# A change to a kernel

A Trainium2 kernel in Tile. Each change is traced through the code before it is run; then its result is given, and at the end why.

## The inputs

From the reference program:

~~~python
kernel_name = 'mk_gnn_ffn_d1_gnn_r8_61fc6c'
~~~

The reference program's inputs, by name, type and shape:

~~~text
x: float32 [384, 1024]
src: int32 [12288]
dst: int32 [12288]
edge_type_5: int32 [12288]
L0_gnn_edge_type_weights: float32 [4]
L0_gnn_wq: float32 [1024, 1024]
L0_gnn_bq: float32 [1024]
L0_gnn_wk: float32 [1024, 1024]
L0_gnn_bk: float32 [1024]
L0_gnn_wv: float32 [1024, 1024]
L0_gnn_bv: float32 [1024]
L0_gnn_wiq: float32 [1024, 1024]
L0_gnn_biq: float32 [1024]
L0_gnn_wik: float32 [1024, 1024]
L0_gnn_bik: float32 [1024]
L0_gnn_wiv: float32 [1024, 1024]
L0_gnn_biv: float32 [1024]
L0_gnn_wo: float32 [1024, 1024]
L0_gnn_bo: float32 [1024]
L0_ffn_w1_w: float32 [512, 1024]
L0_ffn_w1_s: float32 [512]
L0_ffn_w2_w: float32 [512, 1024]
L0_ffn_w2_s: float32 [512]
L0_ffn_h1_w: float32 [512, 512]
L0_ffn_h1_s: float32 [512]
L0_ffn_h2_w: float32 [512, 512]
L0_ffn_h2_s: float32 [512]
L0_ffn_w3_w: float32 [1024, 512]
L0_ffn_w3_s: float32 [1024]
~~~

## The kernel

This version passes the check below. Parts that the changes do not touch are left out, as marked.

~~~python
# ... lines 1 to 4 stand in the diff
from concourse.masks import make_identity
from concourse._compat import with_exitstack
FP = mybir.dt.float32
FR = mybir.dt.float32r
BF = mybir.dt.bfloat16
HF = mybir.dt.float16
I32 = mybir.dt.int32
U16 = mybir.dt.uint16
AF = mybir.ActivationFunctionType
ALU = mybir.AluOpType
N = 384
F = 1024
FH = 512
E = 12288
H = 16
D = 64
P = 128
NT = N // P
KF = F // P
KH = FH // P
NCOL = E // P
# ... lines 26 to 33 stand in the diff
FAR = 1e30
BQ, BK, BV, BIQ, BIK, W1S, W2S, H1S, H2S = 0, 8, 16, 24, 32, 40, 44, 48, 52
NVEC = 56
@with_exitstack
def gnn_ffn_kernel(ctx: ExitStack, tc: tile.TileContext, x, edges, etw, vecs, rows,
                   wq, wiq, wk, wik, wv, wiv, wo, w1, w2, h1, h2, w3, out):
    nc = tc.nc
    const = ctx.enter_context(tc.tile_pool(name="const", bufs=1))
    wpool = ctx.enter_context(tc.tile_pool(name="weights", bufs=4))
    act = ctx.enter_context(tc.tile_pool(name="act", bufs=1))
    stage = ctx.enter_context(tc.tile_pool(name="stage", bufs=2))
    small = ctx.enter_context(tc.tile_pool(name="small", bufs=4))
    ps_mm = ctx.enter_context(tc.tile_pool(name="ps_mm", bufs=2, space=bass.MemoryType.PSUM))
    engines = mybir.EngineType
    order = ctx.enter_context(ExitStack())
    order.enter_context(tc.manual_schedule(
        engines={engines.SP, engines.Activation, engines.DVE, engines.PE}))
    xs = act.tile([P, NT, F], FP, name="xs")
    for queue, c in ((nc.sync, slice(0, FH)), (nc.scalar, slice(FH, F))):
        queue.dma_start(xs[:, 0, c], x[:P, c])
    for t in (1, 2):
        nc.sync.dma_start(xs[:, t, :], x[t * P:(t + 1) * P, :])
    ed = const.tile([P, 3, NCOL], I32, name="ed")
    nc.scalar.dma_start(ed, edges)
    wt = const.tile([P, 4], FP, name="wt")
    vec = const.tile([P, NVEC], FP, name="vec")
    row = const.tile([P, 2, F], FP, name="row")
    def load_small():
        nc.sync.dma_start(vec, vecs)
        nc.sync.dma_start(wt, bass.AP(tensor=etw.tensor, offset=etw.offset, ap=[[0, P], [1, 4]]))
    biv = const.tile([P, KF], FP, name="biv")
    def load_rows():
        nc.sync.dma_start(row, bass.AP(tensor=rows.tensor, offset=rows.offset + F,
                                       ap=[[0, P], [F, 2], [1, F]]))
# ... lines 68 to 80 stand in the diff
                    v[:, :, a:b], src[:, c0 + a:c0 + b].rearrange("(k p) n -> p k n", p=P)))
                if a == 0 and between:
                    between()
            views.append(v)
            at += k * n
        return views
    ident = const.tile([P, P], FP, name="ident")
    make_identity(nc, ident)
    eps = const.tile([P, 1], FP, name="eps")
# ... lines 90 to 98 stand in the diff
        if st is None:
            st = small.tile([P, 2, 6], FP, name="st")
            for i in range(2):
                statistics(t, st, i)
        mv = small.tile([P, 2], FP, name="mv")
        nc.vector.bn_aggr(mv, st.rearrange("p a b -> p (a b)"))
        sd = small.tile([P, 1], FP, name="sd")
        nc.scalar.activation(sd, mv[:, 1:2], AF.Sqrt, bias=eps, scale=1.0)
        rs = small.tile([P, 1], FP, name="rs")
        nc.vector.reciprocal(rs, sd)
        mr = small.tile([P, 1], FP, name="mr")
        nc.vector.scalar_tensor_tensor(mr, mv[:, 0:1], -1.0, rs, op0=ALU.mult, op1=ALU.mult)
        return mv, rs, mr
    def layernorm(t, xn, st=None):
        mv, rs, mr = moments(t, st)
        nc.vector.tensor_scalar(xn[:, :FH], xs[:, t, :FH], mv[:, 0:1], rs,
                                op0=ALU.subtract, op1=ALU.mult)
        nc.scalar.activation(xn[:, FH:], xs[:, t, FH:], AF.Identity, bias=mr, scale=rs)
    def matmul_T(w, src, o):
        nk = w.shape[1]
        ps = ps_mm.tile([P, 512], FP, tag="mm", name="ps")
        for k in range(nk):
            nc.tensor.matmul(ps[:, :N], lhsT=w[:, k, o * P:(o + 1) * P], rhs=src[:, k, :],
                             start=(k == 0), stop=(k == nk - 1))
        return ps[:, :N]
    def matmul_R(w, src, t):
        nk = w.shape[1]
        ps = ps_mm.tile([P, 512], FP, tag="mm", name="ps")
        for k in range(nk):
            nc.tensor.matmul(ps[:, :w.shape[2]], lhsT=src[:, k, t * P:(t + 1) * P], rhs=w[:, k, :],
                             start=(k == 0), stop=(k == nk - 1))
        return ps[:, :w.shape[2]]
    halves = lambda name, w: [(f"{name}{i}", [(w, i * FH, (i + 1) * FH)]) for i in range(2)]
    plan = (halves("wq", wq) + halves("wiq", wiq) + halves("wv", wv) + halves("wiv", wiv)
            + halves("wk", wk) + halves("wik", wik) + halves("wo", wo))
    ffn = [("w1", [(w1, 0, FH)]), ("w2", [(w2, 0, FH)]),
           ("h12", [(h1, 0, FH), (h2, 0, FH)]), ("w3", [(w3, 0, F)])]
    early = []
# ... lines 137 to 143 stand in the diff
    lows = const.tile([P, len(pieces)], FP, name="lows")
    def inspect(raws):
        for raw in raws:
            at = lows.shape[1] - len(pieces)
            w, i = pieces.pop(0)
            nc.sync.dma_start(raw, bass.AP(tensor=w.tensor, offset=w.offset + i * P * F,
                                           ap=[[F, P], [1, F]]))
            low = raw.bitcast(U16).rearrange("p (f two) -> p f two", two=2)[:, :, 0]
            nc.scalar.activation(junk, low, AF.Copy, accum_out=lows[:, at:at + 1])
    q2T = act.tile([P, KF, N], FP, name="q2T")
    xT = act.tile([P, KF, N], FP, tag="xT", name="xT")
    with tc.tile_pool(name="edge", bufs=1) as ep, tc.tile_pool(name="krow", bufs=2) as krp, \
# ... lines 156 to 164 stand in the diff
        spare = ep.tile([P, CHUNK], FP, name="spare")
        nc.gpsimd.iota(spare, pattern=[[P, CHUNK]], base=CELLS, channel_multiplier=1,
                       allow_small_or_imprecise_dtypes=True)
        later = jp.bitcast(FP)
        bare = ep.tile([P, NT, N], FP, name="bare")
        edf = ep.tile([P, 2, NCOL], FP, name="edf")
        key = ep.tile([P, NCOL], FP, name="key")
        keyr = ep.tile([NCOL, P], FP, name="keyr")
        sp = ep.tile([P, 4, 4], FP, name="sp")
        sts = [small.tile([P, 2, 6], FP, name="st") for _ in range(NT)]
        mvs, sds, rss, mrs, xn = {}, {}, {}, {}, {}
        wide, narrow = slice(0, FH), slice(FH, F)
# ... lines 177 to 180 left out
        def deviation(t):
            mvs[t] = small.tile([P, 2], FP, name="mv")
            nc.vector.bn_aggr(mvs[t], sts[t].rearrange("p a b -> p (a b)"))
            sds[t] = small.tile([P, 1], FP, name="sd")
            nc.scalar.activation(sds[t], mvs[t][:, 1:2], AF.Sqrt, bias=eps, scale=1.0)
        def scales(t):
            rss[t] = small.tile([P, 1], FP, name="rs")
            nc.vector.reciprocal(rss[t], sds[t])
            mrs[t] = small.tile([P, 1], FP, name="mr")
            nc.vector.scalar_tensor_tensor(mrs[t], mvs[t][:, 0:1], -1.0, rss[t],
                                           op0=ALU.mult, op1=ALU.mult)
            xn[t] = stage.tile([P, F], FP, tag="stage", name="xn")
        def normal(t):
            nc.vector.tensor_scalar(xn[t][:, wide], xs[:, t, wide], mvs[t][:, 0:1], rss[t],
                                    op0=ALU.subtract, op1=ALU.mult)
            nc.scalar.activation(xn[t][:, narrow], xs[:, t, narrow], AF.Identity, bias=mrs[t],
                                 scale=rss[t])
        pts = {}
        def turned(t):
            for g in range(2):
                pts[t, g] = ps_up.tile([P, 4, P], FP, tag="up", name="pt")
                for i in range(4):
                    k = 4 * g + i
                    nc.tensor.transpose(pts[t, g][:, i, :], xn[t][:, k * P:(k + 1) * P], ident)
        def evicted(t, g, copy):
            copy(xT[:, 4 * g:4 * g + 4, t * P:(t + 1) * P], pts.pop((t, g)))
        with tc.tile_pool(name="ps_up", bufs=5, space=bass.MemoryType.PSUM) as ps_up:
# ... lines 208 to 218 left out
            evicted(0, 0, nc.scalar.copy)
# ... lines 220 to 222 left out
            evicted(0, 1, nc.scalar.copy)
# ... lines 224 to 229 left out
            evicted(1, 0, nc.scalar.copy)
            nc.vector.scalar_tensor_tensor(key, edf[:, 0, :], float(N), edf[:, 1, :],
                                           op0=ALU.mult, op1=ALU.add)
            turned(2)
            kt = ps_mm.tile([P, 512], FP, tag="mm", name="kt")
            nc.tensor.transpose(kt[:NCOL, :P], key, ident)
            evicted(1, 1, nc.scalar.copy)
            evicted(2, 0, nc.vector.tensor_copy)
            evicted(2, 1, nc.scalar.copy)
            nc.vector.tensor_copy(keyr, kt[:NCOL, :P])
            nc.sync.dma_start(keyd, keyr)
        nc.vector.scalar_tensor_tensor(sp[:, 0, :], wt, -1.0, wt, op0=ALU.mult, op1=ALU.max)
# ... lines 242 to 251 stand in the diff
        val = ep.tile([P, NCOL], FP, name="val")
        def values():
            ty = ep.tile([P, NCOL], I32, name="ty")
            nc.vector.tensor_scalar(ty, ed[:, 2, :], 3.0, None, op0=ALU.add)
            ty3 = ep.tile([P, NCOL], I32, name="ty3")
# ... lines 257 to 263 stand in the diff
        def keys(c0):
            n = min(CHUNK + DEEP - 1, NCOL - c0)
            kr = krp.tile([P, CHUNK + DEEP - 1, P], FP, tag="kr", name="kr")
            src = keyd[c0:c0 + n, :]
            nc.sync.dma_start(kr[:, :n, :], bass.AP(tensor=src.tensor, offset=src.offset,
                                                    ap=[[0, P], [P, n], [1, P]]))
            return kr.rearrange("p c j -> p (c j)")
        def flight(c):
            return DEEP if c // 16 in DENSE else DEEP - 1
        def targets(c0, krf):
            for j in range(CHUNK):
# ... lines 275 to 277 left out
                nc.vector.scalar_tensor_tensor(jk[:, :w], krf[:, j * P:j * P + w], key[:, c:c + 1],
                                               later[:, :w], op0=ALU.is_equal, op1=ALU.mult,
                                               accum_out=cnt[:, c:c + 1])
            s = slice(c0, c0 + CHUNK)
            lost = krp.tile([P, CHUNK], FP, tag="lost", name="lost")
            nc.vector.scalar_tensor_tensor(lost, cnt[:, s], 0.0, spare, op0=ALU.is_gt, op1=ALU.mult)
            nc.vector.tensor_tensor(cell[:, s], key[:, s], lost, op=ALU.max)
        sent = []
        def after(ins, earlier):
            tc.add_manual_dep(ins, earlier.name, mybir.DependencyInfo(
                mybir.DependencyClass.Sync, mybir.DependencyReason.DATA), reason="table")
        def scatter(c0):
            for c in range(c0, c0 + CHUNK):
                i = nc.gpsimd.indirect_dma_start(
                    out=tab, in_=val[:, c:c + 1], in_offset=None,
                    out_offset=bass.IndirectOffsetOnAxis(ap=cell[:, c:c + 1], axis=0)).ins
                for other in sent[max(c - flight(c) + 1, 0):]:
                    tc.declare_no_dep(i, other, reason="no cell in common")
# ... lines 296 to 302 stand in the diff
            c0 = next(asked, None)
            if c0 is not None:
                krs.append(keys(c0))
        def chunk(more=True):
            c0 = len(sent)
            targets(c0, krs.pop(0))
            if c0 == 0:
                values()
            scatter(c0)
            if more:
                ask()
        ask()
        ask()
        nc.sync.dma_start(cells, bare)
        def project(src, name, bias):
            dst = act.tile([P, KF, N], FP, tag="t", name=name, bufs=2)
            for half in range(2):
                (w,) = queue.pop(0)
                for i in range(4):
                    o = 4 * half + i
                    ps = matmul_T(w, src, i)
                    nc.scalar.activation(dst[:, o, :], ps, AF.Identity, bias=bias[:, o:o + 1])
                prefetch()
            return dst
        def minus(to, a, b):
            nc.vector.tensor_tensor(to, a, b, op=ALU.subtract)
        def quarters(src, n):
            return [src[:, k:k + HK, r:r + n] for r in (0, n) for k in (0, HK)]
        def row_sums(src, n, **place):
            sums = act.tile([P, 4, HK, n], FP, name="sums", **place)
            s1, s2, s3, s4 = (sums[:, i] for i in range(4))
            a11, a12, a21, a22 = quarters(src, n)
            minus(s3, a11, a21)
            nc.vector.tensor_add(s1, a21, a22)
            minus(s2, s1, a11)
            minus(s4, a12, s2)
            return s1, s2, s3, s4
        def blocks(at=0):
            left, right = queue[at][0], queue[at + 1][0]
# ... lines 342 to 353 stand in the diff
                for k in range(HK):
                    nc.tensor.matmul(ps[o // 2][:, o % 2, :HN], lhsT=w[:, k, o * P:(o + 1) * P],
# ... lines 356 to 362 stand in the diff
            c11, c12, c21, c22 = (dst[:, o:o + HK, r:r + HN] for r, o in
                                  ((0, 0), (0, HK), (HN, 0), (HN, HK)))
            def plus(to, ps, more):
                for p in range(2):
                    o = slice(2 * p, 2 * p + 2)
                    nc.vector.tensor_add(to[:, o, :], ps[p], more[:, o, :])
            def finish(to, ps, more, column):
                for o in range(4):
                    nc.vector.scalar_tensor_tensor(
                        to[:, o, :], ps[o // 2][:, o % 2, :], bias[:, column + o:column + o + 1],
                        more[:, o, :], op0=ALU.add, op1=ALU.add)
            m1 = product(b11, a11)
# ... lines 375 to 383 stand in the diff
            m2 = product(b21, a12)
            beside[2]()
            finish(c11, m2, c11, 0)
            minus(b21, b21, b11)
            m5 = product(b12, s1)
            plus(c12, m5, c12)
            finish(c22, m5, c21, HK)
            beside[3]()
            finish(c12, product(b22, s4), c12, HK)
            finish(c21, product(b21, a22), c21, 0)
            for _ in range(2):
                queue.pop(0)
                prefetch()
# ... lines 397 to 404 stand in the diff
            ask()
            chunk(False)
            prefetch()
            ask()
            sums_x = row_sums(xT, HN, tag="k2T")
# ... lines 410 to 425 stand in the diff
            def product_R(steps):
                ps = ps_st.tile([P, 512], FP, tag="st", name="ps")
                for i, (x, w) in enumerate(steps):
                    nc.tensor.matmul(ps, lhsT=x, rhs=w, start=i == 0, stop=i == len(steps) - 1)
                return ps
            def block(x, w):
                return product_R([(x[:, k, :], w[:, k, :]) for k in range(HK)])
            def last_tile(half):
# ... lines 434 to 449 stand in the diff
            add(c21, m7, c12)
            add(c11, m2, c11)
            minus(b21, b21, b11)
# ... lines 453 to 470 stand in the diff
    k2T = act.tile([P, KF, N], FP, tag="k2T", name="k2T")
    ps_ff = ctx.enter_context(tc.tile_pool(name="ps_ff", bufs=4, space=bass.MemoryType.PSUM))
    late = ctx.enter_context(tc.tile_pool(name="late", bufs=1))
# ... lines 474 to 484 stand in the diff
            inspect([raw[:, i, :] for i in range(NT)])
        inspect([stage.tile([P, F], FP, tag="stage", name="raw") for _ in range(n)])
    with tc.tile_pool(name="attn", bufs=1) as ap, \
            tc.tile_pool(name="ps_pt", bufs=2, space=bass.MemoryType.PSUM) as ps_pt:
# ... lines 489 to 506 stand in the diff
            for j in range(2):
                sc = bank("sc")
                r = slice(j * D, (j + 1) * D)
                nc.tensor.matmul(sc[:, :N], lhsT=q2T[r, pair, t * P:(t + 1) * P],
                                 rhs=k2T[r, pair, :], start=True, stop=True)
                out.append(sc)
            return out
        def exponentials(u, scs):
            t = u % NT
            es[u] = []
            dens[u] = small.tile([P, 2], FP, name="den")
# ... lines 518 to 524 stand in the diff
                es[u].append(e)
        def normalised(u):
            rd = small.tile([P, 2], FP, name="rd")
            nc.vector.reciprocal(rd, dens.pop(u))
            for j, e in enumerate(es[u]):
                nc.vector.tensor_scalar(e, e, rd[:, j:j + 1], None, op0=ALU.mult)
        def transposed(u):
            pair, t = divmod(u, NT)
            out = []
            for j, e in enumerate(es.pop(u)):
                pt = ps_pt.tile([P, NT, P], FP, tag="pt", name="pp")
                for m in range(NT):
                    nc.tensor.transpose(pt[:, m, :], e[:, m * P:(m + 1) * P], ident)
                out.append((pTs[pair % 2][:, j * NT:(j + 1) * NT, t * P:(t + 1) * P], pt))
            return out
        def weighted(pair):
            av = ps_mm.tile([P, 512], FP, tag="mm", name="av")
            for m in range(NT):
                for j in range(2):
                    h = 2 * pair + j
                    nc.tensor.matmul(av[j * D:(j + 1) * D, :N], lhsT=v2[:, m, h * D:(h + 1) * D],
                                     rhs=pTs[pair % 2][:, j * NT + m, :],
                                     start=(m == 0), stop=(m == NT - 1))
            nc.scalar.activation(aT[:, pair, :], av[:, :N], AF.Identity,
                                 bias=biv[:, pair:pair + 1])
        units = H // 2 * NT
# ... lines 551 to 563 stand in the diff
            if s >= 2 and max(slots[s - 2]) >= NT * pairs + NT - 1:
                weighted(pairs)
                pairs += 1
            for i in range(2):
                if i < len(old):
                    pt = transposed(old[i])
                    nc.vector.tensor_copy(*pt[0])
                    nc.scalar.copy(*pt[1])
# ... lines 572 to 600 stand in the diff
    def remainder(lo, full, hi):
        nc.vector.tensor_tensor(lo, full, hi.bitcast(FP), op=ALU.subtract)
    def transpose_x2(t):
        for g in range(2):
            pt = ps_out.tile([P, 4, P], FP, tag="out", name="pt")
            for i in range(4):
                k = 4 * g + i
                nc.tensor.transpose(pt[:, i, :], xn[:, t, k * P:(k + 1) * P], ident)
# ... lines 609 to 646 stand in the diff
            for n, (w, x, k) in enumerate(todo):
                nc.tensor.matmul(ps[:, rows], lhsT=w[:, k, o * P:(o + 1) * P], rhs=x[:, k, rows],
                                 start=n == 0, stop=n == len(todo) - 1)
        def products(w, src):
            return [(w, src[i], k) for i in parts for k in range(w.shape[1])]
        def accumulate(groups, nk):
            for k in range(nk):
                for ps, operands in groups:
                    for i in parts:
                        l, r = operands(i, k)
                        nc.tensor.matmul(ps, lhsT=l, rhs=r, start=(i, k) == (0, 0),
                                         stop=(i, k) == (len(parts) - 1, nk - 1))
        taken = []
        def bank():
            taken.append(len(taken) % 3)
            if taken[-1] == 2:
                return ps_mm.tile([P, 512], FP, tag="mm", name="ps")
            return ps_ff.tile([P, 512], FP, tag="ff", name="ps")
        if not fast:
            plan.extend(ffn)
            for _ in ffn:
                prefetch()
            (w1s,), (w2s,), h12, (w3s,) = [queue.pop(0) for _ in ffn]
            transpose_x2(NT - 1)
            x2T = [act.tile([P, KF, N], FP, tag="xT", name="x2T")]
            nc.vector.tensor_add(x2T[0], x2[0].bitcast(FP), x2[1].bitcast(FP))
        else:
            (w1s,), (w2s,) = early
            h12, (w3s,) = [load_w(*p, rounded=True) for p in ffn[2:]]
            x2T = x2
        def hidden():
            a = act.tile([P, KF, N], FR if fast else FP, tag="t", name="g", bufs=2)
            return [a[:, i * KH:(i + 1) * KH, :] for i in parts]
# ... lines 680 to 682 left out
        if fast:
            two, one = slice(0, 2 * P), slice(2 * P, N)
            for n, (o, w) in enumerate(order_ff[:3]):
                if n == 2:
                    transpose_x2(NT - 1)
                ahead[o, id(w)] = bank()
                mm_T(ahead[o, id(w)], products(w, x2T), o, two)
        for o in range(KH):
            ps = []
            for w in (w1s, w2s):
                p = ahead.get((o, id(w)))
                if p is None:
                    p = bank()
                    mm_T(p, products(w, x2T), o, slice(0, N))
# ... lines 697 to 705 stand in the diff
                nc.scalar.copy(g[0][:, o, :], full)
                remainder(g[1][:, o, :], full, g[0][:, o, :])
        loaded = small.tile([P, 1], FP, name="loaded")
        nc.scalar.activation(loaded, eps, AF.Gelu)
        for w, s in zip(h12, (H1S, H2S)):
            g2 = hidden()
            for some in (range(3), range(3, KH)):
                ps = [(bank()[:, :N], lambda i, k, o=o: (w[:, k, o * P:(o + 1) * P], g[i][:, k, :]))
# ... lines 714 to 720 stand in the diff
                        remainder(g2[1][:, o, :], full, g2[0][:, o, :])
            g = g2
        y = act.tile([P, NT, F], FP, tag="t", name="y", bufs=2)
        half = FH // 2
        ends = [(t, a, a + FH) for t in range(NT) for a in (0, FH)][:-1]
        ends += [(NT - 1, FH, FH + half), (NT - 1, FH + half, F)]
        for some in (ends[:3], *([e] for e in ends[3:])):
            ps = [(bank()[:, :b - a], lambda i, k, t=t, a=a, b=b: (
                g[i][:, k, t * P:(t + 1) * P], w3s[:, k, a:b])) for t, a, b in some]
            accumulate(ps, KH)
            for (t, a, b), (p, _) in zip(some, ps):
                nc.vector.tensor_mul(y[:, t, a:b], p, row[:, 1, a:b])
                nc.vector.tensor_add(y[:, t, a:b], y[:, t, a:b], xs[:, t, a:b])
                nc.sync.dma_start(out[t * P:(t + 1) * P, a:b], y[:, t, a:b])
    with tc.If(low_bits == 0, preferred_fallthrough_block=True) as exact:
# ... lines 736 to 739 left out
def kernel(**inputs):
    import numpy as np
    import concourse.bacc as bacc
    from concourse.bass_utils import run_bass_kernel_spmd
    a = {k: np.asarray(v) for k, v in inputs.items()}
# ... lines 745 to 748 left out
    ins = {
        "x": np.ascontiguousarray(a["x"]),
        "edges": np.ascontiguousarray(np.stack(
            [a[n].reshape(NCOL, P).T for n in ("src", "dst", "edge_type_5")], axis=1)),
        "etw": np.ascontiguousarray(g("edge_type_weights")),
        "vecs": np.ascontiguousarray(np.concatenate(
            [col(g(n)) for n in ("bq", "bk", "bv", "biq", "bik")]
            + [col(f(n)) for n in ("w1_s", "w2_s", "h1_s", "h2_s")], axis=1)),
        "rows": np.ascontiguousarray(np.stack([g("biv"), g("bo"), f("w3_s")])),
        **{n: T(g(n)) for n in ("wq", "wiq", "wk", "wik", "wv", "wiv", "wo")},
# ... lines 759 to 761 left out
    args = [nc.dram_tensor(f"in_{n}", v.shape, mybir.dt.from_np(v.dtype), kind="ExternalInput").ap()
            for n, v in ins.items()]
    out = nc.dram_tensor("out", (N, F), FP, kind="ExternalOutput").ap()
    with tile.TileContext(nc) as tc:
        gnn_ffn_kernel(tc, *args, out)
    r = run_bass_kernel_spmd(nc, [{f"in_{n}": v for n, v in ins.items()}], core_ids=[0])
    return r.results[0]["out"]
~~~

## The check

Each version is built for the chip and then run in the instruction-level simulator with its race detector on. The run must end, and the outputs must be finite and agree with the reference within bounds. A version can fail by a data race, a semaphore race, a deadlock, NaN or inf, wrong values, a read of memory that it has not written, or a refusal by the build. The simulator fills memory that was never written with NaN and refuses most reads of bytes that still belong to an earlier tile. Tile gives a tile its slot at its first write; tiles of one tag take their slots in the order in which the code first writes them, while other ready work may be reordered; a deadlock over slots is found when the kernel is built. The race detector takes semaphore waits and drains, with what follows from them, as order. Queue order serves between TensorE's matmuls and transposes, except in the row-tile case below; on another engine it does not order a compute instruction's write after an earlier compute instruction's read, whatever the distance. It also counts as data races, when nothing orders them, two engines on one PSUM bank and 32-partition quadrant, reads included; two matmuls from different row tiles of one tiling mode into one bank and quadrant; and two Pool instructions in which different Q7 cores both read or both write the same 16 partitions, the cores being counted from each operand's start partition. A wait on an engine's compute instruction covers its earlier compute instructions. Most reads of SBUF or PSUM bytes last written under another tensor's name are refused, padding included.

## Change 1, to the kernel above

~~~diff
--- before.py
+++ after.py
@@ -1,4 +1,5 @@
 from contextlib import ExitStack
+from itertools import chain
 import concourse.bass as bass
 import concourse.tile as tile
 from concourse import mybir
@@ -26,8 +27,7 @@
 HN = N // 2
 HK = KF // 2
 DEEP = 3
-DENSE = (0, 1, 2, 4)
-AHEAD = 3
+DENSE = (0, 1, 2, 4, 5)
 CHUNK = 8
 CELLS = N * N
 EPS = 1e-5
@@ -68,13 +68,13 @@
         with nc.allow_non_contiguous_dma(reason="a number per feature"):
             nc.sync.dma_start(biv, bass.AP(tensor=rows.tensor, offset=rows.offset,
                                            ap=[[1, P], [P, KF]]))
-    def load_w(name, parts, rounded=False, between=None):
+    def load_w(name, parts, rounded=False, late=False, between=None):
         w = wpool.tile([P, 8 * FH], FR if rounded else FP, tag="w", name=name)
         views, at = [], 0
         for src, c0, c1 in parts:
             k, n = src.shape[0] // P, c1 - c0
             v = w[:, at:at + k * n].rearrange("p (k n) -> p k n", k=k)
-            queue = nc.gpsimd if rounded else nc.sync
+            queue = nc.gpsimd if rounded or late else nc.sync
             cuts = (0, n // 2, n) if between else (0, n)
             for a, b in zip(cuts, cuts[1:]):
                 tc.keep_in_program_order(queue.dma_start(
@@ -90,9 +90,8 @@
     nc.vector.memset(eps, EPS)
     ones = const.tile([P, 1], FP, name="ones")
     nc.vector.memset(ones, 1.0)
-    negw = const.tile([P, 4], FP, name="negw")
-    biks = const.tile([P, KF], FP, name="biks")
-    nmask = const.tile([P, NT, N], FP, name="nmask")
+    w8 = const.tile([P, 4], FP, name="w8")
+    mask = const.tile([P, NT, N], FP, name="mask")
     def statistics(t, st, i):
         nc.vector.bn_stats(st[:, i, :], xs[:, t, i * FH:(i + 1) * FH])
     def moments(t, st=None):
@@ -137,7 +136,8 @@
     queue = []
     def prefetch(between=None):
         if plan:
-            queue.append(load_w(*plan.pop(0), between=between))
+            name, parts = plan.pop(0)
+            queue.append(load_w(name, parts, late=name[:2] == "wo", between=between))
     prefetch(load_small)
     pieces = [(w, i) for w in (w1, w2, h1, h2, w3)
               for i in range(w.shape[0] * w.shape[1] // (P * F))]
@@ -156,9 +156,9 @@
             tc.tile_pool(name="table", bufs=1, space=bass.MemoryType.DRAM) as dram:
         tab = dram.tile([CELLS + CHUNK * P, 1], FP, name="tab")
         keyd = dram.tile([NCOL, P], FP, name="keyd")
-        nc.gpsimd.memset(nmask, 0.0)
+        nc.gpsimd.memset(mask, 0.0)
         for t in range(NT):
-            nc.gpsimd.affine_select(nmask[:, t, :], nmask[:, t, :], pattern=[[1, N]], base=-t * P,
+            nc.gpsimd.affine_select(mask[:, t, :], mask[:, t, :], pattern=[[1, N]], base=-t * P,
                                     channel_multiplier=-1, compare_op=ALU.not_equal, fill=1.0)
         jp = ep.tile([P, DEEP * P], I32, name="jp")
         nc.gpsimd.iota(jp, pattern=[[1, DEEP * P]], base=0, channel_multiplier=-1)
@@ -242,10 +242,10 @@
         nc.scalar.activation(sp[:, 1, :], sp[:, 0, :], AF.Exp, scale=-1.0)
         nc.scalar.activation(sp[:, 2, :], sp[:, 1, :], AF.Ln, bias=1.0, scale=1.0)
         nc.vector.tensor_scalar(later, jp, 0.0, None, op0=ALU.is_gt)
-        nc.vector.tensor_scalar(bare, nmask, 0.0, FAR, op0=ALU.is_equal, op1=ALU.mult)
+        nc.vector.tensor_scalar(bare, mask, 0.0, -8.0 * FAR, op0=ALU.is_equal, op1=ALU.mult)
         nc.vector.scalar_tensor_tensor(sp[:, 3, :], wt, 0.0, sp[:, 2, :], op0=ALU.max, op1=ALU.add)
-        nc.vector.tensor_scalar(negw, sp[:, 3, :], -1.0, None, op0=ALU.mult)
-        nc.vector.scalar_tensor_tensor(bare, nmask, negw[:, 3:4], bare, op0=ALU.mult, op1=ALU.add)
+        nc.vector.tensor_scalar(w8, sp[:, 3, :], 8.0, None, op0=ALU.mult)
+        nc.vector.scalar_tensor_tensor(bare, mask, w8[:, 3:4], bare, op0=ALU.mult, op1=ALU.add)
         cells = tab[:CELLS, 0].rearrange("(t p m) -> p t m", t=NT, p=P)
         cnt = ep.tile([P, NCOL], FP, name="cnt")
         cell = ep.tile([P, NCOL], I32, name="cell")
@@ -257,7 +257,7 @@
             nc.vector.tensor_single_scalar(ty3, ty, 3, op=ALU.bitwise_and)
             for j in range(4):
                 vj = ep.tile([P, NCOL], FP, tag="vj", name="vj")
-                nc.vector.tensor_scalar(vj if j else val, ty3, float(j), negw[:, j:j + 1],
+                nc.vector.tensor_scalar(vj if j else val, ty3, float(j), w8[:, j:j + 1],
                                         op0=ALU.is_equal, op1=ALU.mult)
                 if j:
                     nc.vector.tensor_add(val, val, vj)
@@ -296,7 +296,6 @@
                 for other in sent[max(c - DEEP, 0):max(c - flight(c) + 1, 0)]:
                     after(i, other)
                 sent.append(i)
-        nc.vector.tensor_scalar(biks, vec[:, BIK:BIK + KF], -0.125, None, op0=ALU.mult)
         krs = []
         asked = iter(range(0, NCOL, CHUNK))
         def ask():
@@ -342,12 +341,13 @@
             return left[:, :HK, :], right[:, :HK, :], left[:, HK:, :], right[:, HK:, :]
         def third(at=0):
             b11, b12, b21, b22 = blocks(at)
-            t3 = tp.tile([P, HK, FH], FP, tag="t3", name="t3")
-            minus(t3, b22, b12)
-            return t3
-        def first():
-            b11, b12, b21, b22 = blocks()
-            minus(b12, b12, b11)
+            minus(b12, b22, b12)
+        def paired(w, g):
+            w = w.rearrange("p k (g h c) -> p k g h c", h=2, c=P)[:, :, g]
+            return [w[:, k:k + HK, :, h] for k in (0, HK) for h in (0, 1)]
+        def paired_third(w):
+            b11, b12, b21, b22 = paired(w, slice(0, 2))
+            minus(b12, b22, b12)
         def product(w, x):
             ps = [ps_st.tile([P, 2, 256], FP, tag="st", name="ps") for _ in range(2)]
             for o in range(4):
@@ -356,7 +356,7 @@
                                      rhs=x[:, k, :], start=(o % 2, k) == (0, 0),
                                      stop=(o % 2, k) == (1, HK - 1))
             return [p[:, :, :HN] for p in ps]
-        def project_fast(src, sums, t3, dst, bias, beside):
+        def project_fast(src, sums, dst, bias, beside):
             b11, b12, b21, b22 = blocks()
             s1, s2, s3, s4 = sums
             a11, a12, a21, a22 = quarters(src, HN)
@@ -375,9 +375,10 @@
             for p in range(2):
                 nc.scalar.copy(c11[:, 2 * p:2 * p + 2, :], m1[p])
             beside[0]()
-            m7 = product(t3, s3)
-            nc.vector.tensor_add(b11, b11, t3)
+            m7 = product(b12, s3)
+            nc.vector.tensor_add(b11, b11, b12)
             beside[1]()
+            minus(b12, b22, b11)
             m6 = product(b11, s2)
             plus(c12, m6, c11)
             plus(c21, m7, c12)
@@ -397,8 +398,7 @@
             return dst
         nothing = lambda: None
         inputs = [*range(HK, KF), *range(HK)]
-        with tc.tile_pool(name="third", bufs=1) as tp, \
-                tc.tile_pool(name="ps_st", bufs=6, space=bass.MemoryType.PSUM) as ps_st:
+        with tc.tile_pool(name="ps_st", bufs=6, space=bass.MemoryType.PSUM) as ps_st:
             prefetch()
             chunk(False)
             prefetch()
@@ -410,16 +410,13 @@
             chunk()
             load_rows()
             qT = project(xT, "qT", vec[:, BQ:])
-            t3 = third()
-            first()
+            third()
             chunk()
             sums_q = row_sums(qT, HN, tag="v2")
-            t3s = []
-            project_fast(qT, sums_q, t3, q2T, vec[:, BIQ:],
-                         [chunk, chunk, chunk, lambda: t3s.append(third(2))])
+            project_fast(qT, sums_q, q2T, vec[:, BIQ:],
+                         [nothing, lambda: (chunk(), chunk()), chunk, lambda: third(2)])
             vT = act.tile([P, KF, N], FP, tag="t", name="vT", bufs=2)
-            project_fast(xT, sums_x, t3s.pop(), vT, vec[:, BV:],
-                         [first, chunk, chunk, lambda: (t3s.append(third(2)), chunk())])
+            project_fast(xT, sums_x, vT, vec[:, BV:], [nothing, chunk, chunk, chunk])
             v2 = act.tile([P, NT, F], FP, tag="v2", name="v2")
             (a11, a12, a21, a22), (b11, b12, b21, b22) = quarters(vT, P), blocks()
             c11, c12, c21, c22 = (v2[:, t, c:c + FH] for t in (0, 1) for c in (0, FH))
@@ -434,16 +431,16 @@
                 return product_R([(vT[:, k, 2 * P:], queue[half][0][:, k, :]) for k in inputs])
             def add(to, ps, more):
                 nc.vector.tensor_add(to, ps, more)
-            t3 = t3s.pop()
             nc.scalar.copy(c11, block(a11, b11))
             s1, s2, s3, s4 = row_sums(vT, P, tag="t", bufs=2)
+            chunk()
+            nc.scalar.copy(v2[:, 2, FH:], last_tile(1))
+            third()
+            chunk()
             nc.scalar.copy(v2[:, 2, :FH], last_tile(0))
-            chunk()
-            nc.vector.tensor_add(b11, b11, t3)
-            nc.scalar.copy(v2[:, 2, FH:], last_tile(1))
-            chunk()
+            nc.vector.tensor_add(b11, b11, b12)
+            m7 = block(s3, b12)
             minus(b12, b22, b11)
-            m7 = block(s3, t3)
             m6 = block(s2, b11)
             m2 = block(a12, b21)
             add(c12, m6, c11)
@@ -453,18 +450,18 @@
             m5 = block(s1, b12)
             add(c12, m5, c12)
             add(c22, m5, c21)
-            t3 = third(2)
+            third(2)
             add(c12, block(s4, b22), c12)
             add(c21, block(a22, b21), c21)
             for _ in range(2):
                 queue.pop(0)
                 prefetch()
-            read = nc.gpsimd.dma_start(nmask, cells).ins
+            read = nc.gpsimd.dma_start(mask, cells).ins
             for i in sent[-DEEP:]:
                 after(read, i)
             biased = lambda t: lambda: nc.vector.tensor_add(xs[:, t, :], xs[:, t, :], row[:, 0, :])
             kT = act.tile([P, KF, N], FP, tag="t", name="kT", bufs=2)
-            project_fast(xT, sums_x, t3, kT, vec[:, BK:], [first, *(biased(t) for t in range(NT))])
+            project_fast(xT, sums_x, kT, vec[:, BK:], [biased(t) for t in range(NT)] + [lambda: paired_third(queue[2][0])])
     wik = [queue.pop(0)[0] for _ in range(2)]
     wos = [queue.pop(0)[0] for _ in range(2)]
     aT = act.tile([P, KF, N], FP, tag="xT", name="aT")
@@ -474,11 +471,15 @@
     junk = late.tile([P, F], BF, name="junk")
     def bank(name="ps"):
         return ps_ff.tile([P, 512], FP, tag="ff", name=name)
-    def out_steps(ps, t, half, k0, k1):
+    begun = {}
+    def out_steps(ps, t, half, k0, k1, end=KF, start=0):
         for k in range(k0, k1):
             nc.tensor.matmul(ps, lhsT=aT[:, k, t * P:(t + 1) * P], rhs=wos[half][:, k, :],
-                             start=k == 0, stop=k == KF - 1)
-        return k1
+                             start=k == start, stop=k == end - 1)
+    def begin(t, half, k0, k1):
+        ps, _, start = begun.get((t, half)) or (bank(), k0, k0)
+        out_steps(ps, t, half, k0, k1, start=start)
+        begun[t, half] = ps, k1, start
     def inspect_more(trio, n=0):
         if trio:
             raw = act.tile([P, NT, F], FP, tag="t", name="raw", bufs=2)
@@ -489,18 +490,52 @@
         pTs = [act.tile([P, KF, N], FP, tag="t", name="pTa", bufs=2),
                ap.tile([P, 2 * NT, N], FP, name="pTb")]
         es, dens = {}, {}
-        def project_k2():
-            for o in range(KF):
-                ps = ps_mm.tile([P, 512], FP, tag="mm", name="ps")
-                for k in inputs:
-                    nc.tensor.matmul(ps[:, :N], lhsT=wik[o // 4][:, k, o % 4 * P:(o % 4 + 1) * P],
-                                     rhs=kT[:, k, :], start=k == inputs[0], stop=k == inputs[-1])
-                    if k == inputs[-1]:
-                        nc.scalar.activation(k2T[:, o, :], ps[:, :N], AF.Identity,
-                                             bias=biks[:, o:o + 1], scale=-0.125)
-                        if o % 4 == 3:
-                            early.append(load_w(*ffn[o // 4], rounded=True))
-                    yield
+        s1, s2, s4 = (ap.tile([P, HK, HN], FP, name=f"s{i}") for i in (1, 2, 4))
+        a11, a12, a21, a22 = quarters(kT, HN)
+        waiting = []
+        def flush():
+            while waiting:
+                waiting.pop()()
+        def project_k2(half, g, lag):
+            b11, b12, b21, b22 = paired(wik[half], g)
+            c = k2T[:, 4 * half:4 * half + 4, :].rearrange("p (g h) n -> p g h n", h=2)[:, g]
+            c11, c12, c21, c22 = (c[:, :, h, r:r + HN] for r in (0, HN) for h in (0, 1))
+            n = g.stop - g.start
+            def copies(ps):
+                nc.scalar.copy(c11, ps)
+                nc.scalar.copy(c12, ps)
+                nc.vector.tensor_add(b11, b11, b12)
+            def finish(to, ps, more, h):
+                for i in range(n):
+                    o = BIK + 4 * half + 2 * (g.start + i) + h
+                    nc.vector.scalar_tensor_tensor(to[:, i, :], ps[:, i, :], vec[:, o:o + 1],
+                                                   more[:, i, :], op0=ALU.add, op1=ALU.add)
+            def m2(ps):
+                finish(c11, ps, c11, 0)
+                minus(b21, b21, b11)
+            def m7(ps):
+                nc.vector.tensor_add(c22, ps, c12)
+                minus(b12, b22, b11)
+            def m5(ps):
+                nc.vector.tensor_add(c12, ps, c12)
+                finish(c22, ps, c22, 1)
+            for w, x, use in ((b11, a11, copies), (b21, a12, m2),
+                              (b11, s2, lambda ps: nc.vector.tensor_add(c12, ps, c12)),
+                              (b12, a21, m7), (b21, a22, lambda ps: finish(c21, ps, c22, 0)),
+                              (b12, s1, m5), (b22, s4, lambda ps: finish(c12, ps, c12, 1))):
+                ps = ps_mm.tile([P, 2, 256], FP, tag="mm", name="ps")
+                for i in range(n):
+                    for k in range(HK):
+                        nc.tensor.matmul(ps[:, i, :HN], lhsT=w[:, k, i, :], rhs=x[:, k, :],
+                                         start=(i, k) == (0, 0), stop=(i, k) == (n - 1, HK - 1))
+                        if i * HK + k == lag - 1:
+                            flush()
+                        yield
+                waiting.append(lambda ps=ps[:, :n, :HN], use=use: use(ps))
+                if lag == 0:
+                    flush()
+            if g.stop == 2:
+                early.append(load_w(*ffn[half], rounded=True))
         def scores(u):
             pair, t = divmod(u, NT)
             out = []
@@ -518,7 +553,7 @@
             for j, sc in enumerate(scs):
                 e = ap.tile([P, N], FP, tag="e", name="e", bufs=9)
                 lo = small.tile([P, 1], FP, name="lo")
-                nc.vector.tensor_tensor_reduce(e, sc[:, :N], nmask[:, t, :], 1.0, 3e38,
+                nc.vector.tensor_tensor_reduce(e, sc[:, :N], mask[:, t, :], -0.125, 3e38,
                                                op0=ALU.add, op1=ALU.min, accum_out=lo)
                 nc.scalar.activation(e, e, AF.Exp, bias=lo, scale=-1.0,
                                      accum_out=dens[u][:, j:j + 1])
@@ -551,13 +586,18 @@
         slots = [[0], *([u, u + 1] for u in range(1, units - 1, 2)), [units - 1]]
         loaded = small.tile([P, 1], FP, name="loaded")
         nc.scalar.activation(loaded, eps, AF.Exp)
-        k2 = project_k2()
-        done, pairs, left = 0, 0, (KF - AHEAD) * KF
-        for _ in range(AHEAD * KF):
-            next(k2)
-        begun = []
+        nc.vector.tensor_add(s1, a21, a22)
+        minus(s2, s1, a11)
+        for step, _ in enumerate(project_k2(0, slice(0, 2), 0)):
+            if step == 2 * HK:
+                minus(a21, a11, a21)
+                minus(s4, a12, s2)
+        paired_third(wik[1])
+        k2 = chain(*(project_k2(1, slice(g, g + 1), 3) for g in range(2)))
+        steps, done, pairs = 2 * 7 * HK, 0, 0
         for s, new in enumerate(slots):
             old = slots[s - 1] if s else []
+            flush()
             scs = [scores(u) for u in new]
             for u, sc in zip(new, scs):
                 exponentials(u, sc)
@@ -572,29 +612,33 @@
                 if i < len(new):
                     normalised(new[i])
                 if i == 0:
-                    share = min(7 + -(-(left - 7) * s // (len(slots) - 3)), left) - done
+                    share = min(10 + -(-(steps - 10) * s // 8), steps) - done
                     for _ in range(share):
                         next(k2)
                     done += share
-                    if s >= len(slots) - 2:
-                        if not begun:
-                            begun.append((bank(), 0))
-                        ps, k = begun.pop()
-                        begun.append((ps, out_steps(ps, 0, 0, k, k + 3)))
-            if s in (1, 3, 5, 7, 9, 10):
+                    if done == steps:
+                        for _ in k2:
+                            pass
+                    if s in (9, 10):
+                        ps = ps_mm.tile([P, 512], FP, tag="mm", name="ps")
+                        out_steps(ps, 0, s - 9, 0, HK, HK)
+                        half = slice((s - 9) * FH, (s - 8) * FH)
+                        nc.vector.tensor_add(xs[:, 0, half], ps, xs[:, 0, half])
+                    elif s == 11:
+                        begin(0, 0, HK, HK + 2)
+                        begin(0, 1, HK, HK + 1)
+                    elif s == 12:
+                        begin(0, 0, HK + 2, KF - 1)
+                        begin(0, 1, HK + 1, KF - 1)
+            if s in (1, 2, 3, 4, 5, 7, 9, 10):
                 inspect_more(False, 1)
-        out_steps(begun[0][0], 0, 0, KF - 2, KF - 1)
-        begun = [(begun[0][0], KF - 1), (bank(), KF - 1)]
-        out_steps(begun[1][0], 0, 1, 0, KF - 2)
+        begin(1, 0, 0, KF - 1)
         pt = transposed(units - 1)
         nc.scalar.copy(*pt[0])
         nc.vector.tensor_copy(*pt[1])
-        out_steps(begun[1][0], 0, 1, KF - 2, KF - 1)
-        begun.append((bank(), 4))
-        out_steps(begun[2][0], 1, 0, 0, 4)
+        begin(1, 1, 0, 5)
         weighted(pairs)
-        out_steps(begun[2][0], 1, 0, 4, KF - 1)
-        begun[2] = (begun[2][0], KF - 1)
+        begin(1, 1, 5, KF - 1)
     ps_out = ctx.enter_context(tc.tile_pool(name="ps_out", bufs=2, space=bass.MemoryType.PSUM))
     xn = act.tile([P, NT, F], FP, tag="v2", name="xn")
     x2 = [act.tile([P, KF, N], FR, tag=tag, name="x2") for tag in ("q2T", "k2T")]
@@ -609,38 +653,43 @@
             hi, lo = (x[:, 4 * g:4 * g + 4, t * P:(t + 1) * P] for x in x2)
             nc.scalar.copy(hi, pt)
             remainder(lo, pt, hi)
-    def multiply_out(t, half):
-        ps, k = begun.pop(0) if begun else (bank(), 0)
-        out_steps(ps, t, half, k, KF)
+    def multiply_out(t, half, upto=KF):
+        if (t, half) not in begun:
+            begun[t, half] = bank(), 0, 0
+        ps, k, start = begun[t, half]
+        out_steps(ps, t, half, k, upto, start=start)
+        begun[t, half] = ps, upto, start
         return ps
     def add_out(ps, t, half, st):
         c = slice(half * FH, (half + 1) * FH)
         nc.vector.tensor_add(xs[:, t, c], ps, xs[:, t, c])
         statistics(t, st, half)
     inspect_more(True)
-    for t in range(NT):
+    for t in range(NT - 1):
         st = small.tile([P, 2, 6], FP, name="st")
-        add_out(multiply_out(t, 0), t, 0, st)
-        if t == 2:
-            transpose_x2(1)
-            fl = ps_mm.tile([P, 512], FP, tag="mm", name="fl")
-            nc.tensor.matmul(fl[:1, :1], lhsT=any_low, rhs=ones, start=True, stop=True)
-            flag = const.tile([1, 1], I32, name="flag")
-            nc.vector.tensor_copy(flag, fl[:1, :1])
-        ps = multiply_out(t, 1)
-        if t == 2:
-            low_bits = nc.values_load(flag[0:1, 0:1], min_val=0, max_val=P)
-        add_out(ps, t, 1, st)
+        for half in range(2):
+            add_out(multiply_out(t, half), t, half, st)
         layernorm(t, xn[:, t, :], st)
-        if t == 0:
-            inspect_more(True, 1)
-        elif t == 1:
-            transpose_x2(0)
-            inspect_more(True)
-            assert not pieces
-            any_low = small.tile([P, 1], FP, name="any_low")
-            nc.vector.tensor_reduce(any_low, lows, axis=mybir.AxisListType.X, op=ALU.max)
-            nc.vector.tensor_scalar(any_low, any_low, 1.0, None, op0=ALU.min)
+        inspect_more(t > 0, 2 - 2 * t)
+    assert not pieces
+    last = multiply_out(2, 0)
+    transpose_x2(0)
+    any_low = small.tile([P, 1], FP, name="any_low")
+    nc.vector.tensor_reduce(any_low, lows, axis=mybir.AxisListType.X, op=ALU.max)
+    nc.vector.tensor_scalar(any_low, any_low, 1.0, None, op0=ALU.min)
+    st = small.tile([P, 2, 6], FP, name="st")
+    add_out(last, 2, 0, st)
+    multiply_out(2, 1, HK)
+    transpose_x2(1)
+    fl = ps_mm.tile([P, 512], FP, tag="mm", name="fl")
+    nc.tensor.matmul(fl[:1, :1], lhsT=any_low, rhs=ones, start=True, stop=True)
+    flag = const.tile([1, 1], I32, name="flag")
+    nc.vector.tensor_copy(flag, fl[:1, :1])
+    last = multiply_out(2, 1)
+    low_bits = nc.values_load(flag[0:1, 0:1], min_val=0, max_val=P)
+    add_out(last, 2, 1, st)
+    layernorm(2, xn[:, 2, :], st)
+    ffp = ctx.enter_context(tc.tile_pool(name="ffp", bufs=2))
     def rest(fast):
         parts = range(2 if fast else 1)
         def mm_T(ps, todo, o, rows):
@@ -697,9 +746,9 @@
                 else:
                     mm_T(p, products(w, x2T), o, one)
                 ps.append(p[:, :N])
-            sl = stage.tile([P, N], FP, tag="sl", name="sl")
+            sl = ffp.tile([P, N], FP, tag="sl", name="sl")
             nc.scalar.activation(sl, ps[0], AF.Silu, scale=vec[:, W1S + o:W1S + o + 1])
-            full = stage.tile([P, N], FP, tag="gf", name="gf") if fast else g[0][:, o, :]
+            full = ffp.tile([P, N], FP, tag="gf", name="gf") if fast else g[0][:, o, :]
             nc.vector.scalar_tensor_tensor(full, ps[1], vec[:, W2S + o:W2S + o + 1], sl,
                                            op0=ALU.mult, op1=ALU.mult)
             if fast:
@@ -714,7 +763,7 @@
                       for o in some]
                 accumulate(ps, KH)
                 for o, (p, _) in zip(some, ps):
-                    full = stage.tile([P, N], FP, tag="gf", name="gf") if fast else g2[0][:, o, :]
+                    full = ffp.tile([P, N], FP, tag="gf", name="gf") if fast else g2[0][:, o, :]
                     nc.scalar.activation(full, p, AF.Gelu, scale=vec[:, s + o:s + o + 1])
                     if fast:
                         nc.vector.tensor_copy(g2[0][:, o, :], full)
~~~

### Trace

1. Diff, in order.
 - `chain` imported; `DENSE` gains 5; `AHEAD` removed.
 - `load_w` gets `late`: `wo0`, `wo1` load on the Pool queue.
 - `negw`/`nmask`/`biks` become `w8`/`mask`/nothing, with sign and scale changed.
 - `third` writes into b12; pool `third` is gone; `first` is gone.
 - `project_fast` and the v2 block use b12 for T3, then T1. The chunk calls move.
 - `project_k2` becomes a seven-product scheme with delayed evictions, tag "mm".
 - `begun` becomes a dict; output sums start earlier; inspection counts change.
 - The tail is reordered; `sl`/`gf` move to `ffp`.

2. `DENSE`. `c // 16` runs 0 to 5, so columns 80..95 now keep three scatters in flight. Does a boundary open where an earlier column checked too few successors? Blocks 4 and 5 (64..95) are now both dense, so 78 and 79 check as dense columns do; the only sparse-to-dense edge, 63/64, is old. At c=80, `after` covers sent[77:78] and no-dep covers 78 and 79. At c=95, `after` names 92 and the table read names 93, 94, 95; the chains c→c-3 reach all others. The clip of `w` at the end is on a left-out line, but c=95 with flight 2 would already pass the loaded 8 rows, so a clip exists. Closed on printed facts.

3. Chunk count. NCOL/CHUNK = 12. The first `project_fast` had 3 and has 2+1; the second had 3 and has 3; v2 had 2 and has 2. `len(sent)` and `krs` stay in step.

4. T3 in place. `third`: b12 = b22-b12 = T3. `product(b12, s3)`; b11 += b12 gives T2; `minus(b12, b22, b11)` gives b22-T2 = old b12-b11 = T1, before `product(b12, s1)`. `third(2)` in the last beside of qT acts on queue[2..3] = wv, before the pops. In v2, `last_tile(1)` reads raw b12 and b22 before `third()`; `last_tile(0)` reads raw b11 before the add; m7 reads T3 before the minus. The later `third(2)` prepares wk. All four consumers receive T3 exactly once.

5. Signs. `bare` = -8e30 off the diagonal, plus 8·w on it; table values are 8·w. The score line has scale -0.125 over (sc+mask): -sc/8 - w, or 1e30 for no edge, as the old negated form gave. k2T is now unscaled with bias `vec[BIK+...]`, so dropping `biks` is consistent. The result depends on the scale acting after op0 and before the min; the Trainium skill does not say, and the operand positions are unchanged.

6. `project_k2` algebra. `paired` splits 512 columns as g(2) h(2) c(128) and returns b11, b12, b21, b22; the `c` slices match `quarters`. T3 for wik[0] is made by beside[3] of kT (queue[2] = wik0); wik[1] by `paired_third(wik[1])`. Uses: c11=c12=M1, b11=T2; c11+=M2, b21-=T2; c12+=M6; c22=M7+c12, b12=T1; c21=c22+a22·(b21-T2); c12+=M5, c22+=M5; c12+=s4·b22. These are the Winograd sums. Bias is added once per block: c11, c21, c22, c12.
 - In the first half, step 8 is the first matmul of product 1; there a21 becomes S3 and s4 is made. Product 3 (steps 24..31) reads a21, after the change; s1 read the raw a21 earlier. The second half reuses S3.
 - With lag 3: copies flush inside product 1, T2 before product 2; m2 flushes in product 2, T4 before product 4; m7 flushes in product 4, T1 before product 5. Each operand is ready when traced.

7. Can "mm" (2 slots) lock? A waiting tile and the current one fill both. A product's tile starts only after the one two back is flushed. `weighted` comes after the flush at the head of each s, so av takes the second slot, and its ScalarE read precedes further k2 steps. At s=9, 10 `ps_mm.tile` follows the k2 share: steps = 56, at s=8 min(10+46, 56) = 56, the generator is drained, and s=9 flushes the last. No third live tile exists. First trip: 10 steps leave product 1 waiting and product 2 half done, two slots; s=1 flushes.

8. Are k2T blocks ready for `scores`? Pair 4 begins with u=12 at s=6; after s=5 done is 39, above 28. Pair 6 begins with u=18 at s=9, after the final flush. Yes. Accumulation inside one bank uses `start` only at (0,0); the Trainium skill's PSUM page states that a first_mm clears the bank's bits, so i=1 overwrites disjoint columns.

9. Output sums. `weighted` runs at s=3,5,6,8,9,11,12 for pairs 0..6. s=9 and 10 need k 0..3: present. s=11 needs 4 and 5: pair 5 is done at that s. s=12 needs 6: done. `begin(1,1,5,7)` follows pair 7. Starts are stored (HK for t=0, 0 for t=1), and stop falls at k=7 in `multiply_out`. Tile 0 gets k 0..3 through `xs`, and k 4..7 later; each k once.
 - "ff" banks: at s=12 two begun plus two scores = 4; then (1,0) and (1,1) fill 4 after the scores are read. t=0 releases two before (2,0). Fits. ps_mm 2 + ps_ff 4 + ps_pt 2, later ps_out 2, is 8.

10. Inspection: 16 pieces. 8 in attention, 3 after, 2 at t=0, 3 at t=1: 16; `assert not pieces` holds. `any_low` is reduced afterwards.

11. Weight slots: wk0/wk1 free for wo0/wo1 on the Pool queue, traced after `read`; that read waits only on scatters, and the wo loads on kT products. w1 and w2 follow, taking the wik slots. No cycle.

12. SBUF in attention, bytes per partition: const about 14,944; weights 65,536; act 7×12,288 = 86,016; stage 8,192; small about 1,408; late 2,048; total 178,144. attn: pTb 9,216, e 13,824, s1/s2/s4 9,216 = 32,256. Sum 210,400 against about 208 KiB (the Trainium skill's SBUF page). It fits by about 2,400, as far as printed tiles show. Earlier, the removed pool and the smaller stage lower the edge peak; `ffp` adds 6,144 after attn has closed.

13. Operands: DVE views such as `b12` of `paired` have three free dimensions; each DVE op takes at most one PSUM input. `chain` is imported, and `late` in `load_w` is a parameter, distinct from the pool.

14. Weighing: no fault was met. The riskiest access is the extra "mm" tile at s=9, closed by done reaching 56 at s=8 and the flush heading s=9; next is the narrow SBUF margin. The forecast is that the check passes.

Verdict before the run: it passes the check (chance of passing: 77 in 100).

### Result

The version passed the check. It also gave the right result on a Trainium2 chip.

## Why change 1 passed

A near version deadlocked:

~~~text
DeadlockException: Deadlock detected!
Tile w2_2170 (needed by I-2171, InstDMACopy from kernel.py::80) is waiting for a slot of tag 'w' of pool 'weights' (bufs=4); all of that tag's slots are held by w1_1598, wik1_1324, wo0_1485, wo1_1487.
Tile av_1784 (needed by I-1785, InstMatmult from kernel.py::579) is waiting for a slot of tag 'mm' of pool 'ps_mm' (bufs=2); all of that tag's slots are held by ps_1731, ps_1738.
Tile raw_1972 (needed by I-1973, InstDMACopy from kernel.py::149) is waiting for a slot of tag 'stage' of pool 'stage' (bufs=2); all of that tag's slots are held by raw_1830, raw_1895.
[cut]
~~~

From that version to this one:

~~~diff
--- before.py
+++ after.py
@@ -493,4 +493,8 @@
         s1, s2, s4 = (ap.tile([P, HK, HN], FP, name=f"s{i}") for i in (1, 2, 4))
         a11, a12, a21, a22 = quarters(kT, HN)
+        waiting = []
+        def flush():
+            while waiting:
+                waiting.pop()()
         def project_k2(half, g, lag):
             b11, b12, b21, b22 = paired(wik[half], g)
@@ -516,5 +520,4 @@
                 nc.vector.tensor_add(c12, ps, c12)
                 finish(c22, ps, c22, 1)
-            waiting = []
             for w, x, use in ((b11, a11, copies), (b21, a12, m2),
                               (b11, s2, lambda ps: nc.vector.tensor_add(c12, ps, c12)),
@@ -526,12 +529,10 @@
                         nc.tensor.matmul(ps[:, i, :HN], lhsT=w[:, k, i, :], rhs=x[:, k, :],
                                          start=(i, k) == (0, 0), stop=(i, k) == (n - 1, HK - 1))
-                        if waiting and i * HK + k == lag - 1:
-                            waiting.pop()()
+                        if i * HK + k == lag - 1:
+                            flush()
                         yield
                 waiting.append(lambda ps=ps[:, :n, :HN], use=use: use(ps))
                 if lag == 0:
-                    waiting.pop()()
-            for left in waiting:
-                left()
+                    flush()
             if g.stop == 2:
                 early.append(load_w(*ffn[half], rounded=True))
@@ -597,4 +598,5 @@
         for s, new in enumerate(slots):
             old = slots[s - 1] if s else []
+            flush()
             scs = [scores(u) for u in new]
             for u, sc in zip(new, scs):
~~~

The tightest place is tag `mm`, `bufs=2`, where `project_k2`, in its second half (`lag` 3), delays an eviction until matmul 3 of the next product unless a `flush()` comes sooner.

By count, 10+6+6 = 22 steps are done after s=2. That is five products of four matmuls, plus two of the sixth. The fifth is unevicted and the sixth open, so both slots are held. At s=3 `weighted(0)` needs `av`. The new `flush()` at the head of the `s` loop traces the fifth product's `finish(c21, ...)` first, which frees a slot.

The near version lacks that call; its `waiting` was local to the generator. The eviction was traced only in the s=3 share, behind `nc.vector.tensor_copy(*pt[0])`. That copy needs transposes traced after `av` on TensorE. Under `manual_schedule`, `av` waits for the slot, the DVE eviction for the copy, and the copy for TensorE behind `av`.

The message states the slot part: `av_1784` waits while `ps_1731` and `ps_1738` hold `mm`. That these are the fifth and sixth products is likely; the waits of `w2_2170` and `raw_1972` are likely consequences.

The deciding rule, slots held until their last readers have finished, with those readers issued in traced order under `manual_schedule`, comes from the code and the message.

The trace in hindsight. Step 7 decided it: it asked whether the two `mm` slots can lock and closed `av` with the flush at the head of each s. It ran s=0 to 1 and s=9 to 10 but not s=3, where 22 done steps fill both slots and the near version most likely stopped. Step 14 put the greatest risk at s=9; the near run points to the first `av`.

Step 2 rests on a left-out line for the clip of `w`. The build settles that step 12's tiles fit, by its sum with about 2,400 bytes to spare, and step 11's slots. The correct result, on the chip too, settles step 5's doubt about the scale.

To carry over. When PSUM evictions are deferred across a generator's yields, count at every point where another tile of the same tag is first written how many tiles are still unevicted, and where they already fill the tag's `bufs`, check that a pending eviction is traced before that write.
